# A change to a kernel

A Trainium2 kernel in raw Bass. Each change is traced through the code before it is run; then its result is given, and at the end why.

## The inputs

The reference program's inputs, by name, type and shape:

~~~text
L0_attn_x: float32 [8, 256, 128]
L0_attn_wq_sem: float32 [128, 64]
L0_attn_wk_sem: float32 [128, 64]
L0_attn_wq_geo: float32 [128, 64]
L0_attn_wk_geo: float32 [128, 64]
L0_attn_wv: float32 [128, 128]
L0_attn_wo: float32 [128, 128]
L0_attn_k_sem_null: float32 [64]
L0_attn_k_geo_null: float32 [64]
L0_attn_v_null: float32 [128]
L0_ffn_attn_norm_w: float32 [128]
L0_ffn_ffn_norm_w: float32 [128]
L0_ffn_qkv_w: float32 [128, 1536]
L0_ffn_qkv_b: float32 [1536]
L0_ffn_proj_w: float32 [1024, 128]
L0_ffn_proj_b: float32 [128]
L0_ffn_attn_sink: float32 [16]
L0_ffn_gate_w: float32 [128, 32]
L0_ffn_gate_b: float32 [32]
L0_ffn_W_up: float32 [32, 128, 256]
L0_ffn_W_down: float32 [32, 128, 128]
~~~

## The kernel

This version passes the check below. Parts that the changes do not touch are left out, as marked.

~~~python
import math
from contextlib import ExitStack
import numpy as np
import concourse.bass as bass
from concourse import mybir
ACT = mybir.ActivationFunctionType
ALU = mybir.AluOpType
AX = mybir.AxisListType
F32 = mybir.dt.float32
F32R = mybir.dt.float32r
BF16 = mybir.dt.bfloat16
U32 = mybir.dt.uint32
I32 = mybir.dt.int32
BATCH, T, D = 8, 256, 128
P = 128
TILES = BATCH * T // P
TOKENS = BATCH * T
H = 16
G = 4
KV, DH = 4, 64
QB = H * DH // P
# ... lines 22 to 24 left out
E, TOPK, DFF = 32, 4, 128
# ... lines 26 to 28 left out
ROUNDS = BATCH // 2
UNITS = 2 * 2 * 4
REGION = TOKENS + 4 * P
GROUP = 4
NGROUPS = 24
NBLOCKS = GROUP * NGROUPS
# ... lines 35 to 46 stand in the diff
W_PROJ = W_V + KV * DH
W_GATE = W_PROJ + QB * D
# ... lines 49 to 58 left out
T_ID = 8 * T
T_HEAD = T_ID + P
T_IOTA = T_HEAD + H
T_CID = T_IOTA + E
T_PART = T_CID + NBLOCKS
T_BASE = T_PART + 1
T_IOTA16 = T_BASE + E
T_ONE = T_IOTA16 + TILES
T_END = T_ONE + P
B_ID, B_M0, B_M1 = 0, P, P + 512
B_BEFORE = P + 1024
B_UPTO = B_BEFORE + P
B_ONE = B_UPTO + P
B_BASE = B_ONE + P
B_END = B_BASE + E
def shape_constants():
# ... lines 75 to 83 left out
    ffn = rotary(angle, DH ** -0.5, -sign) + rotary(angle, 1.0, -sign)
# ... lines 85 to 91 left out
    iota = np.tile(np.arange(E, dtype=f32), (P, 1))
    blocks = np.tile(np.arange(NBLOCKS, dtype=f32), (P, 1))
    part = np.arange(P, dtype=f32)[:, None]
# ... lines 95 to 101 left out
    before = (query < key).astype(f32)
# ... lines 103 to 110 left out
    def at(self, name, value):
        return self.sems[name], value + self.past[name]
ATTENTION_SIGNALS = dict(
# ... lines 114 to 116 left out
    v_ready=(2, 2), null_ready=(0, 2), scores_full=(8, 8), rowmax=(8, 8), shift_ready=(8, 8), exp_done=(8, 8),
    pT_full=(8, 8), pT_ready=(8, 8), pT1_ready=(4, 4), yraw_ready=(8, 2), y_full=(0, 2), sink_shift=(2, 2),
# ... lines 119 to 128 stand in the diff
FRAME_US, SCORES_US = 5.2, 1.2
HOLD_US = dict(turn_x=(0.6, 1.0), rope=(1.6, 3.0), value=(0.6, 2.5), null=(0.4, 0.8), weigh=(1.0, 1.0), result=(0.3, 16.5),
               turn_p0=(0.65, 1.5), turn_p1=(0.65, 4.0), turn_r=(0.4, 2.5), project=(2.0, 1.0), turn_h=(0.4, 2.0),
# ... lines 132 to 143 stand in the diff
    def unit(self, lag):
        for k, s in self.now:
# ... lines 146 to 148 left out
class Layer:
    def __init__(self, ffn, signals):
        self.ffn, self.signals = ffn, signals
# ... lines 152 to 159 left out
        at = [-1, 0, 1, 2, 3, 4, 5, 6] if ffn else [4, 5, 5, 6, 6, 7, 7]
        self.slots = UNITS + (17 if ffn else 7)
        steps = [[] for _ in range(self.slots)]
        for lt in range(4):
# ... lines 164 to 175 left out
        self.now, self.until, self.last = 0.0, [0.0] * SIDE, [None] * SIDE
# ... lines 177 to 210 left out
    def step(self, frame, k, step, n):
# ... lines 212 to 220 left out
        owner, self.last[bank] = self.last[bank], freed
        return bank, owner
    def freed_by(self, k, b, kind, arg):
# ... lines 224 to 235 left out
        if kind == "project":
            return "x1_ready", 4 * k + arg + 1
        if kind == "turn_h":
            return "h2T_ready", 4 * k + arg + 1
        if kind == "gate":
# ... lines 241 to 250 stand in the diff
        def sb(name, shape, dt=F32):
            return ctx.enter_context(nc.sbuf_tensor(name, shape, dt))
        def sem(name):
            return ctx.enter_context(nc.semaphore(name))
        ps = ctx.enter_context(nc.psum_tensor("ps", [P, 8, 512], F32))
        BANK_SIDE = 4
        BANK_UP, BANK_XT, BANK_HT, BANK_Y = 0, 4, 5, 6
        xr = sb("xr", [P, TILES * D])
        tb = sb("tb", [P, T_END])
        mk = sb("mk", [P, B_END], BF16)
# ... lines 261 to 264 left out
        ident = tb[:, T_ID:T_ID + P]
        head_mask = tb[:, T_HEAD:T_HEAD + H]
        iota = tb[:, T_IOTA:T_IOTA + E]
# ... lines 268 to 270 left out
        nothing = sb("nothing", [P, BLANK])
# ... lines 272 to 306 left out
        x1 = sb("x1", [P, D])
        junk = sb("junk", [P, D])
# ... lines 309 to 322 stand in the diff
        wtop = sb("wtop", [P, TILES, TOPK])
        picks = sb("picks", [P, TOPK, E])
        rsum = sb("rsum", [P, 1])
        minus_one = sb("minus_one", [P, 1])
        pairs = sb("pairs", [P, 2, E])
# ... lines 328 to 339 stand in the diff
        short_by = sb("short_by", [E, 2])
        step_of = sb("step_of", [E, 2])
        nb = sb("nb", [E, P], BF16)
        chosen = sb("chosen", [E, 2, NBLOCKS])
        region_row = sb("region_row", [P, NBLOCKS])
        block_rows = sb("block_rows", [P, NBLOCKS], I32)
        block_w = sb("block_w", [P, NBLOCKS], I32)
        vz = shared[:, 2 * H * T:2 * H * T + 4 * H * 32].rearrange("p (s c h w) -> p s c h w", s=2, c=2, h=H)
        weights = shared
# ... lines 349 to 355 stand in the diff
        ey = yraw[:, :, :].rearrange("p a b -> p (a b)").rearrange("p (s g d) -> p s g d", s=YSLOTS, g=GROUP)
        loaded_first = sem("loaded_first")
        loaded_second = sem("loaded_second")
        loaded_third = sem("loaded_third")
# ... lines 360 to 366 stand in the diff
        stored = sem("stored")
# ... lines 368 to 375 stand in the diff
                                                 for s in ffn_sems}))]
        moe = [Signals(expert_sems, {s: 0 for s in expert_sems}), Signals(expert_sems, EXPERT_SIGNALS)]
# ... lines 378 to 392 left out
        def take(L, steps, front_step, tail_step):
            for k, (ahead, kind, arg), use in steps:
                misc = side_of(L, use)
# ... lines 396 to 414 left out
        def norms_at(L, f, slot, before):
            if not L.ffn:
                yield from ahead_at(L.plan[f], before)
            elif (f - slot) % 8 == 0 and 1 < (f - slot) // 8 + 1 < BATCH:
# ... lines 419 to 429 stand in the diff
            return 2 * (i - 1) if i else QB
# ... lines 431 to 444 left out
        block = ctx.enter_context(nc.Block())
        @block.sync
        def _(sp):
# ... lines 448 to 474 left out
            sp.wait_ge(permuted, 128)
            load(wm[:, M_O:M_END], by_half, loaded_third)
            load(null_v[:, :], null_by_half, loaded_third)
            def attention(L):
# ... lines 479 to 485 stand in the diff
                            .then_inc(pads_zero, 16)
                S = L.signals
                def swap_pairs(b, i):
                    sp.wait_ge(*S.at("sine_ready", L.ropes * b + i + 1))
                    if later(b):
                        sp.wait_ge(*S.at(f"summed{third(i)}", 16 * b))
# ... lines 492 to 497 stand in the diff
                    sp.wait_ge(*S.at("rT_ready", tile + 1))
                    if later(k) or lt > 1:
                        sp.wait_ge(*S.at(f"r_loaded{par}", (32 if L.ffn else 16) * turn))
                    if L.ffn:
                        sp.dma_start(turned[par], rT[:, par, 0:P]).then_inc(S[f"rT_stored{par}"], 16)
# ... lines 503 to 529 left out
                def body():
                    for f, frame in enumerate(L.plan):
# ... lines 532 to 536 left out
                        for kk, lt in at_slot(frame, [4 * lt + 5 + (lt < 3 or not L.ffn) for lt in range(4)]):
                            store_rows(kk, lt)
                            if not L.ffn:
# ... lines 540 to 545 stand in the diff
                body()
            def experts(number):
                S = moe[number]
                L = layers[2 * number]
                for n in range(4):
# ... lines 551 to 574 stand in the diff
                sp.dma_start(out[b].rearrange("(t p) d -> p t d", p=P),
                             xr[:, b * T:(b + 1) * T].rearrange("p (t d) -> p t d", d=D)).then_inc(stored, 16)
            sp.wait_ge(stored, 16 * BATCH)
        @block.tensor
        def _(pe):
            pe.wait_ge(loaded_first, 16 * LOADS[0])
            pe.wait_ge(prep, 11)
            def attention(L):
# ... lines 583 to 611 left out
                def tail_step(k, misc, use, kind, arg):
# ... lines 613 to 620 left out
                    elif kind == "project":
                        pe.wait_ge(*S.at("yT_ready", tile + 1))
                        blocks = QB if L.ffn else 1
                        for n in range(blocks):
                            w = wf[:, W_PROJ + n * D:W_PROJ + (n + 1) * D] if L.ffn else wm[:, M_O:M_O + D]
                            last = pe.matmul(misc[:, 0:D], yT[:, n * P:(n + 1) * P], w,
# ... lines 627 to 633 stand in the diff
                    elif kind == "place":
                        pe.wait_ge(*S.at("pick_ready", tile + 1))
                        pe.matmul(misc[:, 0:E], mk[:, B_BEFORE:B_BEFORE + P], picked[:, :], start=True, stop=False)
# ... lines 637 to 639 left out
                def ffn_scores(k, s, half):
# ... lines 641 to 654 left out
                    for n in range(2):
                        for side in range(2):
                            rows = slice(DH * side, DH * side + DH)
# ... lines 658 to 746 left out
            def experts(number):
                S = moe[number]
# ... lines 749 to 778 stand in the diff
                    if g >= 2:
                        pe.wait_ge(*S.at("h_ready", g - 1))
                    for b in range(GROUP):
# ... lines 782 to 823 left out
        def _(dve):
            for sems in (ffn_sems, mid_sems):
                for name in PRIMED:
# ... lines 827 to 832 stand in the diff
            for a in range(2):
                dve.tensor_scalar(neg_sink[:, 8 * a:8 * a + 8].rearrange("p (b s n) -> p b s n", b=2, s=2),
                                  sinks[:, a, :, :, :], -1.0, None, ALU.mult).then_inc(prep, 1)
            for side in range(2):
                for n in range(2):
                    rows = slice(DH * side, DH * side + DH)
# ... lines 839 to 847 left out
            def attention(L):
# ... lines 849 to 935 left out
                    dve.tensor_copy(pT[:, s % 2, 0, :], ps[:, BANK_SIDE + L.turned[k, s][0][0], :]).then_inc(S["pT_ready"], 1)
# ... lines 937 to 951 left out
                def tail_step(k, misc, use, kind, arg):
# ... lines 953 to 961 left out
                        dve.wait_ge(*S.at("x1_ready", tile + 1))
                        dve.scalar_tensor_tensor(xt, x1[:, :], 0.5, xt, ALU.mult, ALU.add)
                    elif kind == "project":
                        dve.tensor_tensor(xt, misc[:, 0:D], xt, ALU.add).then_inc(S["x1_ready"], 1)
                    elif kind == "gate":
                        G0 = 5 * tile
                        dve.wait_ge(*S.at("place_step", 3 * tile))
# ... lines 969 to 973 left out
                        dve.tensor_scalar(ntop[:, :], top8[:, 0:1], -1.0, None, ALU.mult).then_inc(S["top_shift"], 1)
                        dve.max_index(out=idx[:, :], in_max=top8[:, :], in_values=gl[:, :])\
                            .then_inc(S["gate_step"], 1)
                        dve.wait_ge(*S.at("gate_step", G0 + 3))
                        dve.tensor_copy(idxf[:, :], idx[:, 0:TOPK]).then_inc(S["gate_step"], 1)
                        dve.wait_ge(*S.at("gate_step", G0 + 4))
                        shape = [P, TOPK, E]
                        dve.tensor_tensor(picks[:, :, :], iota.unsqueeze(1).broadcast_to(shape),
                                          idxf[:, :].unsqueeze(2).broadcast_to(shape), ALU.is_equal)\
                            .then_inc(S["gate_step"], 1)
# ... lines 984 to 1001 stand in the diff
                                dve.wait_ge(*S.at("combined", 8 * b + 2 * n + t - 1))
                            xt = xr[:, b * T + t * P:b * T + t * P + P]
                            w = wtop[:, 2 * b + t:2 * b + t + 1, n:n + 1].rearrange("p t k -> p (t k)")
                            dve.scalar_tensor_tensor(xt, answer[:, par, t, n, :], w, xt, ALU.mult, ALU.add)\
                                .then_inc(S["combined"], 1)
                    dve.wait_ge(*S.at("combined", 8 * b + 8))
                    dve.sem_inc(S["settled"], 1)
# ... lines 1009 to 1054 left out
            def experts(number):
                S = moe[number]
                count = ps[0:E, BANK_XT, 0:2 * NBLOCKS].rearrange("e (n c) -> e n c", n=2)
# ... lines 1058 to 1063 stand in the diff
                                  tb[0:E, T_IOTA16:T_IOTA16 + TILES].unsqueeze(1).broadcast_to([E, 2, TILES]), ALU.is_gt)\
                    .then_inc(S["nb_step"], 1)
                dve.wait_ge(*S.at("nb_step", 1))
                dve.tensor_reduce(nb_two[:, :], nb_more[:, :, :], AX.X, ALU.add).then_inc(S["nb_step"], 1)
                dve.wait_ge(*S.at("nb_step", 2))
                dve.tensor_copy(nb[:, :], nb_two[:, 0:1].broadcast_to([E, P])).then_inc(S["nb_step"], 1)
                dve.scalar_tensor_tensor(short_by[:, :], nb_two[:, :], float(-P),
                                         count[:, :, 0:1].rearrange("e n c -> e (n c)"), ALU.mult, ALU.add)\
                    .then_inc(S["nb_step"], 1)
# ... lines 1073 to 1079 left out
                dve.tensor_tensor(chosen[:, 0, :], block[0:E, :], end, ALU.is_ge).then_inc(S["end_step"], 1)
                dve.wait_ge(*S.at("end_step", 1))
                dve.wait_ge(*S.at("nb_step", 6))
                dve.tensor_scalar(chosen[:, 1, :], chosen[:, 0, :], step_of[:, 1:2], None, ALU.mult)\
                    .then_inc(S["end_step"], 1)
                dve.wait_ge(*S.at("end_step", 2))
                dve.tensor_scalar(chosen[0:1, 1, :], chosen[0:1, 1, :], short_by[0:1, 0:1], float(P), ALU.add, ALU.add)\
                    .then_inc(S["end_step"], 1)
                dve.wait_ge(*S.at("plan_full", 1))
                dve.scalar_tensor_tensor(region_row[:, :], block, float(P), plan[:, 1, :], ALU.mult, ALU.add)\
                    .then_inc(S["plan_step"], 1)
                dve.tensor_scalar(block_w[:, :], plan[:, 0, :], float(E - 1), float(EW), ALU.min, ALU.mult)\
                    .then_inc(S["plan_step"], 1)
# ... lines 1093 to 1104 stand in the diff
                        dve.wait_ge(*S.at("h_full", g - 1))
                    up = ps[:, BANK_UP + 2 * (g % 2):BANK_UP + 2 * (g % 2) + 2, :]\
# ... lines 1107 to 1109 left out
                def copy_h(g):
                    dve.wait_ge(*S.at("h_full", g + 1))
                    if g >= 2:
# ... lines 1113 to 1153 stand in the diff
                                if n:
                                    dve.wait_ge(tail_step, 8 * b + 2 * n + t - 1)
# ... lines 1156 to 1161 left out
        def _(act):
# ... lines 1163 to 1219 left out
                        act.wait_ge(*S.at("x1_ready", tile + 1))
# ... lines 1221 to 1227 left out
                        act.wait_ge(*S.at("top_shift", tile + 1))
# ... lines 1229 to 1252 left out
            def experts(number):
# ... lines 1254 to 1260 left out
                def silu(g):
# ... lines 1262 to 1264 left out
                    up = ps[:, BANK_UP + 2 * (g % 2):BANK_UP + 2 * (g % 2) + 2, :]\
                        .rearrange("p a (b f) -> p (a b) f", b=2)
                    act.activation(sg[:, g % 2, :, :], up[:, :, DFF:2 * DFF], ACT.Silu).then_inc(S["sg_ready"], 1)
# ... lines 1268 to 1274 stand in the diff
                copy_x(1)
                silu(0)
                for g in range(NGROUPS + 1):
# ... lines 1278 to 1281 left out
                    if g >= 1:
                        copy_y(g - 1)
# ... lines 1284 to 1290 stand in the diff
                S = L.signals
                def front_step(b, par, misc, use, kind, i):
                    if kind == "rope" and not L.ffn:
                        pool.wait_ge(*S.at("rot_ready", 2 * (L.ropes * b + i) + 2))
                        if later(b):
                            pool.wait_ge(*S.at("scores_full", 8 * (b - 1)))
# ... lines 1297 to 1316 left out
                def spread_keys(b, par, g):
                    pool.wait_ge(*S.at("kT_ready", b + 1))
                    shape = [P, 4, T]
# ... lines 1320 to 1333 left out
                def rms_norm(k, lt):
                    tile = 4 * k + lt
                    pool.wait_ge(*S.at("square_ready", tile + 1))
                    pool.tensor_tensor(msq_eps[:, :], msq[:, :], eps[:, :], ALU.add).then_inc(S["rms_step"], 1)
                    pool.wait_ge(*S.at("rms_step", 2 * tile + 1))
                    pool.tensor_tensor(rms[:, :], msq_eps[:, :], minus_half[:, 0:1], ALU.pow)\
                        .then_inc(S["rms_step"], 1)
# ... lines 1341 to 1351 stand in the diff
                    pool.wait_ge(*S.at("gate_step", 5 * tile + 5))
                    pool.tensor_tensor(pairs[:, :, :], picks[:, 0:2, :], picks[:, 2:4, :], ALU.add)\
                        .then_inc(S["pick_step"], 1)
                    pool.wait_ge(*S.at("pick_step", step + 2))
                    if later(k) or lt > 0:
# ... lines 1357 to 1377 stand in the diff
                        row_out[:, lt, :], None).then_inc(S[f"sent{lt}"], 16)
                def normalise(k, lt):
# ... lines 1380 to 1384 left out
                    pool.wait_ge(*S.at("yraw_ready", UNITS * k + 4 * lt + 4 if L.ffn else tile + 1))
                    pool.wait_ge(*S.at("x1_ready", tile))
                    if not L.ffn:
                        pool.tensor_tensor(nully[:, :], spread[:, par, P:2 * P], null_v[:, 0:1].broadcast_to([P, P]), ALU.mult)\
                            .then_inc(S["null_step"], 1)
                        pool.wait_ge(*S.at("null_step", 2 * tile + 1))
# ... lines 1391 to 1406 stand in the diff
                if L.ffn:
# ... lines 1408 to 1411 left out
                else:
# ... lines 1413 to 1419 stand in the diff
                            normalise(kk, lt)
# ... lines 1421 to 1430 left out
                        if L.ffn:
# ... lines 1432 to 1441 left out
                            for kk, lt in at_slot(frame, [UNITS + 13]):
                                if kk == ROUNDS - 1:
                                    for n in range(TOPK):
                                        send(kk, 2, n)
                        if not L.ffn:
# ... lines 1447 to 1485 stand in the diff
    from concourse.bass_utils import run_bass_kernel_spmd
# ... lines 1487 to 1504 left out
    rows = np.concatenate([bias[nqk:], a["ffn_proj_b"], a["ffn_attn_sink"], a["ffn_gate_b"], a["attn_v_null"]])[None, :]
# ... lines 1506 to 1518 left out
~~~

## The check

Each version is built for the chip and then run in the instruction-level simulator with its race detector on. The run must end, and the outputs must be finite and agree with the reference within bounds. A version can fail by a data race, a semaphore race, a deadlock, NaN or inf, wrong values, a read of memory that it has not written, or a refusal by the build. The simulator fills memory that was never written with NaN and refuses most reads of bytes that still belong to an earlier tile. The race detector takes semaphore waits and drains, with what follows from them, as order. Queue order serves between TensorE's matmuls and transposes, except in the row-tile case below; on another engine it does not order a compute instruction's write after an earlier compute instruction's read, whatever the distance. It also counts as data races, when nothing orders them, two engines on one PSUM bank and 32-partition quadrant, reads included; two matmuls from different row tiles of one tiling mode into one bank and quadrant; and two Pool instructions in which different Q7 cores both read or both write the same 16 partitions, the cores being counted from each operand's start partition. A wait on an engine's compute instruction covers its earlier compute instructions. Most reads of SBUF or PSUM bytes last written under another tensor's name are refused, padding included.

## Change 1, to the kernel above

~~~diff
--- before.py
+++ after.py
@@ -35,12 +35,12 @@
 assert TOKENS * TOPK // P + E - 1 <= NBLOCKS
 XROWS = E * REGION + 2 * P
 NO_ROWS = E * REGION + P
-STRIPE = P * D
+RW = D + 8
+STRIPE = P * RW
 BLANK = 8 * D
 EW = 2 * DFF + D
 XSLOTS = 7
 YSLOTS = 4
-BY_POOL = 2
 RING = 4
 W_QK, W_V = 0, (QB + KB) * P
 W_SKIP = (QB + KB) * P
@@ -119,10 +119,10 @@
     sink_exp=(2, 2), denom=(2, 2), rinv_ready=(2, 2), null_step=(0, 4), rT_ready=(2, 2), rT_stored0=(16, 16), rT_stored1=(16, 16),
     r_loaded0=(32, 16), r_loaded1=(32, 16), yT_ready=(2, 2), vz_zero=(0, 1),
     base_ready=(1, 0), x1_ready=(2, 2), square_ready=(2, 0), rms_step=(4, 0), h2_ready=(2, 0), h2T_ready=(2, 0),
-    gate_step=(10, 0), pick_step=(8, 0), pick_ready=(2, 0), picked=(2, 0), place_step=(6, 0),
-    top_shift=(2, 0), top_exp=(2, 0), sent0=(32, 0), sent1=(32, 0), sent2=(32, 0), sent3=(32, 0), placed=(2, 0),
-    gathered0=(0, 64), gathered1=(0, 64), combined=(0, 8), settled=(0, 1), )
-PRIMED = ("exp_done", "pT_ready", "pT1_ready", "yraw_ready", "scores_full", "x1_ready", "place_step", "picked", "placed")
+    gate_step=(10, 0), pick_step=(6, 0), pick_ready=(2, 0), picked=(2, 0), place_step=(6, 0),
+    top_shift=(2, 0), top_exp=(2, 0), sent0=(32, 0), sent1=(32, 0), sent2=(32, 0), sent3=(32, 0), coded=(2, 0),
+    gathered0=(0, 8), gathered1=(0, 8), combined=(0, 8), settled=(0, 1), )
+PRIMED = ("exp_done", "pT_ready", "pT1_ready", "yraw_ready", "scores_full", "x1_ready", "place_step", "picked")
 def primed(name):
     return int(name in PRIMED)
 SIDE = 4
@@ -132,12 +132,11 @@
                gate=(0.3, 0.8), place=(0.3, 0.8))
 SLOT_TURNS = [len(range(n, NGROUPS, XSLOTS)) for n in range(XSLOTS)]
 EXPERT_SIGNALS = dict(
-    w_loaded=16 * E, count_full=1, nb_step=6, end_full=1, end_step=3, plan_full=1, plan_step=5,
-    **{f"x_loaded{n}": 16 * (GROUP - BY_POOL) * SLOT_TURNS[n] for n in range(XSLOTS)},
-    **{f"x_pooled{n}": 16 * BY_POOL * SLOT_TURNS[n] for n in range(XSLOTS)},
+    w_loaded=16 * E, count_full=1, nb_step=6, end_full=1, end_step=3, plan_full=1, plan_step=3, own_ready=1,
+    **{f"x_loaded{n}": 16 * GROUP * SLOT_TURNS[n] for n in range(XSLOTS)},
     x_full=NGROUPS, xT_ready=NGROUPS, up_full=NGROUPS, sg_ready=NGROUPS, h_ready=NGROUPS, h_full=NGROUPS,
     hT_ready=NGROUPS, y_full=NGROUPS, y_ready=NGROUPS,
-    **{f"y_stored{n}": 16 * (NGROUPS // YSLOTS) for n in range(YSLOTS)}, at_step=12, at_ready=4)
+    **{f"y_stored{n}": 16 * NGROUPS // YSLOTS * GROUP for n in range(YSLOTS)}, at_step=3 * NGROUPS, at_ready=NGROUPS)
 class Frame:
     def __init__(self, now, steps, weigh):
         self.now, self.steps, self.weigh = now, steps, weigh
@@ -241,10 +240,10 @@
             return "gate_step", 5 * (4 * k + arg) + 1
         return "place_step", 3 * (4 * k + arg) + 1
 def build(nc, x, table, masks, ffn_w, mid_w, columns, rows, w_up, w_down, out):
-    routed = nc.dram_tensor("routed", (XROWS, D), F32).ap()
+    routed = nc.dram_tensor("routed", (XROWS, RW), F32).ap()
     by_half = nc.dram_tensor("by_half", (P, D), F32).ap()
     null_by_half = nc.dram_tensor("null_by_half", (P, 1), F32).ap()
-    answers = nc.dram_tensor("answers", (NBLOCKS * P, D), F32).ap()
+    answers = nc.dram_tensor("answers", (TOKENS * TOPK + NBLOCKS * P, D), F32).ap()
     turned = [nc.dram_tensor(f"turned_{n}", (H, P), F32).ap() for n in range(2)]
     turned_both = [nc.dram_tensor(f"turned_both_{n}", (H, VD, 2 * P), F32).ap() for n in range(2)]
     with ExitStack() as ctx:
@@ -309,14 +308,12 @@
         msq = sb("msq", [P, 1])
         msq_eps = sb("msq_eps", [P, 1])
         rms = sb("rms", [P, 1])
-        row_out = sb("row_out", [P, 4, D])
+        row_out = sb("row_out", [P, 4, RW])
         h2T = sb("h2T", [P, P])
         gl = sb("gl", [P, E])
         top8 = sb("top8", [P, 8])
         idx = sb("idx", [P, 8], U32)
         idxf = sb("idxf", [P, TOPK])
-        experts_of = sb("experts_of", [P, TILES, TOPK])
-        place_of = sb("place_of", [P, TILES, TOPK])
         ntop = sb("ntop", [P, 1])
         etop = sb("etop", [P, TOPK])
         esum = sb("esum", [P, 1])
@@ -328,12 +325,12 @@
         picked = sb("picked", [P, E], BF16)
         earlier = sb("earlier", [P, E + 1], BF16)
         ranks = sb("ranks", [P, TOPK, E])
-        place = sb("place", [P, TOPK])
         row_at = sb("row_at", [P, 4, TOPK], U32)
-        first_at = sb("first_at", [P, E])
-        matched = sb("matched", [P, 4 * TOPK, E])
-        moved = sb("moved", [P, 4 * TOPK])
-        answer_at = sb("answer_at", [P, TILES, TOPK], U32)
+        own_row = sb("own_row", [P, NBLOCKS, 1 + TOPK])
+        slot_of = sb("slot_of", [P, NBLOCKS, 1 + TOPK])
+        matched = sb("matched", [P, GROUP, 1 + TOPK])
+        slot = sb("slot", [P, GROUP])
+        answer_at = sb("answer_at", [P, NGROUPS, GROUP], U32)
         answer = swapped[:, 0:4, :].rearrange("p a b -> p (a b)").rearrange("p (s t k d) -> p s t k d", s=2, t=2, k=TOPK)
         nb_more = sb("nb_more", [E, 2, TILES])
         nb_two = sb("nb_two", [E, 2])
@@ -349,7 +346,7 @@
         by_expert = shared[:, :].rearrange("p (e f) -> p e f", e=E)
         last_answers = shared[:, 0:TILES * TOPK * D].rearrange("p (t k d) -> p t k d", t=TILES, k=TOPK)
         queries = qT[:, :, :, :].rearrange("p a b c -> p (a b c)")
-        rows_in = queries[:, 0:XSLOTS * GROUP * D].rearrange("p (s g d) -> p s g d", s=XSLOTS, g=GROUP)
+        rows_in = queries[:, 0:XSLOTS * GROUP * RW].rearrange("p (s g d) -> p s g d", s=XSLOTS, g=GROUP)
         probs = prob[:, :, :, :].rearrange("p a b c -> p (a b c)")
         eT, sg, eh, ehT = (probs[:, 1024 * n:1024 * (n + 1)].rearrange("p (s g d) -> p s g d", s=2, g=GROUP)
                            for n in range(4))
@@ -360,7 +357,8 @@
         cleared = sem("cleared")
         permuted = sem("permuted")
         pads_zero = sem("pads_zero")
-        tail_gathered = [sem(f"tail_gathered{n}") for n in range(RING, TILES)]
+        slots_named = sem("slots_named")
+        tail_loaded = [sem(f"tail_loaded{n}") for n in range(BATCH)]
         tail_step = sem("tail_step")
         prep = sem("prep")
         phase_done = sem("phase_done")
@@ -368,8 +366,6 @@
         mid_sems = {s: sem(f"mid_{s}") for s, n in ATTENTION_SIGNALS.items() if n[1]}
         ffn_sems = {s: sem(f"ffn_{s}") for s, n in ATTENTION_SIGNALS.items() if n[0]}
         expert_sems = {s: sem(f"expert_{s}") for s in EXPERT_SIGNALS}
-        tail_gathered = [ffn_sems[f"sent{n}"] for n in range(RING)] + tail_gathered
-        at_rest = [2 * BATCH * ATTENTION_SIGNALS[f"sent{n}"][0] for n in range(RING)] + [0] * (TILES - RING)
         layers = [Layer(True, Signals(ffn_sems, {s: primed(s) for s in ffn_sems})),
                   Layer(False, Signals(mid_sems, {s: primed(s) for s in mid_sems})),
                   Layer(True, Signals(ffn_sems, {s: primed(s) + int(BATCH * ATTENTION_SIGNALS[s][0])
@@ -419,11 +415,8 @@
                 yield (f - slot) // 8 + 1, (f - slot) // 8 % 2 ^ 1
         def fetches_at(frame):
             for k, s in frame.now:
-                if k < ROUNDS - 1:
-                    if s < 8:
-                        yield 2 * k + 2, 0, s
-                    elif s < 16:
-                        yield 2 * k + 3, 1, s - 8
+                if k < ROUNDS - 1 and s in (0, 8):
+                    yield 2 * k + 2 + s // 8, s // 8
         def third(i):
             return (i + 1) // 2
         def block_of(i):
@@ -479,7 +472,7 @@
                 if L.ffn:
                     if L is layers[0]:
                         sp.dma_start(routed[NO_ROWS:XROWS, :].rearrange("(p r) d -> p (r d)", p=P),
-                                     nothing[:, 0:D]).then_inc(pads_zero, 16)
+                                     nothing[:, 0:RW]).then_inc(pads_zero, 16)
                         ahead = routed[0:E * REGION, :].rearrange("(e r) d -> e (r d)", e=E)[:, 0:STRIPE]
                         sp.dma_start(ahead.rearrange("e (c n) -> e c n", n=BLANK),
                                      nothing[0:E, :].unsqueeze(1).broadcast_to([E, STRIPE // BLANK, BLANK]))\
@@ -492,6 +485,10 @@
                     for n in range(2):
                         sp.dma_start(swapped[n:P:2, i, :], rot_b[1 - n:P:2, i, :])\
                             .then_inc(S[f"swapped{third(i)}"], 16)
+                def fetch(c, par):
+                    sp.dma_start(answer[:, par, :, :, :].rearrange("p t k d -> p t (k d)"),
+                                 answers[2 * P * TOPK * c:2 * P * TOPK * (c + 1), :]
+                                 .rearrange("(t p k) d -> p t (k d)", t=2, k=TOPK)).then_inc(S[f"gathered{par}"], 16)
                 def store_rows(k, lt):
                     tile, par = 4 * k + lt, lt % 2
                     turn = 2 * k + lt // 2
@@ -540,6 +537,15 @@
                                 spread_rows(kk, lt)
                         if L.ffn and 8 <= f < 8 + E:
                             load_experts((f - 8) // 2 * 2, f % 2)
+                        if not L.ffn:
+                            for c, par in fetches_at(frame):
+                                sp.wait_ge(*S.at("combined", 8 * (c - 1)))
+                                fetch(c, par)
+                if not L.ffn:
+                    for n in range(YSLOTS):
+                        sp.wait_ge(*moe[0].at(f"y_stored{n}", 16 * NGROUPS // YSLOTS * GROUP))
+                    for par in range(2):
+                        fetch(par, par)
                 if L.ffn:
                     for i in range(L.ropes):
                         swap_pairs(0, i)
@@ -551,24 +557,24 @@
                     sp.wait_ge(*L.signals.at(f"sent{n}", BATCH * 32))
                 sp.wait_ge(pads_zero, 32)
                 sp.wait_ge(*S.at("plan_step", 3))
-                def store(g):
-                    sp.wait_ge(*S.at("y_ready", g + 1))
-                    sp.dma_start(answers[P * GROUP * g:P * GROUP * (g + 1), :].rearrange("(b p) d -> p b d", p=P),
-                                 ey[:, g % YSLOTS, :, :]).then_inc(S[f"y_stored{g % YSLOTS}"], 16)
                 for g in range(NGROUPS):
-                    blocks = range(BY_POOL, GROUP)
                     rows = [sp.value_load(block_rows[0:1, GROUP * g + b:GROUP * g + b + 1], min_val=0,
-                                          max_val=XROWS - P) for b in blocks]
+                                          max_val=XROWS - P) for b in range(GROUP)]
                     if g >= XSLOTS:
                         sp.wait_ge(*S.at("x_full", g - XSLOTS + 1))
-                    for b, at in zip(blocks, rows):
+                        sp.wait_ge(*S.at("at_ready", g - XSLOTS + 1))
+                    for b, at in enumerate(rows):
                         sp.dma_start(rows_in[:, g % XSLOTS, b, :], routed[bass.ds(at, P), :])\
                             .then_inc(S[f"x_loaded{g % XSLOTS}"], 16)
-                    if g >= XSLOTS:
-                        store(g - XSLOTS)
-                for g in range(NGROUPS - XSLOTS, NGROUPS):
-                    store(g)
-            sp.wait_ge(cleared, 1)
+                if number:
+                    sp.wait_ge(*S.at("y_full", NGROUPS))
+                    for n in range(YSLOTS):
+                        sp.wait_ge(*S.at(f"y_stored{n}", 16 * NGROUPS // YSLOTS * GROUP))
+                    for c in range(BATCH):
+                        sp.dma_start(last_answers[:, 2 * c:2 * c + 2, :, :].rearrange("p t k d -> p t (k d)"),
+                                     answers[2 * P * TOPK * c:2 * P * TOPK * (c + 1), :]
+                                     .rearrange("(t p k) d -> p t (k d)", t=2, k=TOPK)).then_inc(tail_loaded[c], 16)
+            sp.wait_ge(cleared, 3)
             program(sp, attention, experts)
             for b in range(BATCH):
                 sp.wait_ge(tail_step, 8 * (b + 1))
@@ -627,7 +633,7 @@
                                              start=(n == 0), stop=(n == blocks - 1))
                     elif kind == "turn_h":
                         pe.wait_ge(*S.at("h2_ready", tile + 1))
-                        last = pe.transpose(misc[:, 0:P], row_out[:, lt, :], ident)
+                        last = pe.transpose(misc[:, 0:P], row_out[:, lt, 0:D], ident)
                     elif kind == "gate":
                         pe.wait_ge(*S.at("h2T_ready", tile + 1))
                         last = pe.matmul(misc[:, 0:E], h2T[:, :], wf[:, W_GATE:W_GATE + E], start=True, stop=True)
@@ -749,30 +755,26 @@
                 ones = tb[0:E, T_ONE:T_ONE + P]
                 pe.wait_ge(*layers[2 * number].signals.at("picked", TILES))
                 for n in range(2):
-                    pe.matmul(ps[0:E, BANK_XT, n * NBLOCKS:(n + 1) * NBLOCKS], earlier[:, n:n + E],
-                              mk[:, B_ONE:B_ONE + NBLOCKS], start=True, stop=True)
-                pe.matmul(ps[:, BANK_Y + 1, E:2 * E], mk[:, B_ONE:B_ONE + P], earlier[:, 0:E],
-                          start=True, stop=True).then_inc(S["count_full"], 1)
+                    last = pe.matmul(ps[0:E, BANK_XT, n * NBLOCKS:(n + 1) * NBLOCKS], earlier[:, n:n + E],
+                                     mk[:, B_ONE:B_ONE + NBLOCKS], start=True, stop=True)
+                last.then_inc(S["count_full"], 1)
                 pe.wait_ge(*S.at("nb_step", 3))
                 pe.matmul(ps[0:E, BANK_HT, 0:NBLOCKS], mk[0:E, B_UPTO:B_UPTO + E], nb[:, 0:NBLOCKS],
-                          start=True, stop=True)
-                pe.matmul(ps[:, BANK_Y + 1, 0:E], nb[:, :], mk[0:E, B_UPTO:B_UPTO + E],
                           start=True, stop=True).then_inc(S["end_full"], 1)
                 pe.wait_ge(*S.at("end_step", 3))
                 pe.matmul(ps[:, BANK_Y, 0:2 * NBLOCKS], ones, chosen[:, :, :].rearrange("e a b -> e (a b)"),
                           start=True, stop=True).then_inc(S["plan_full"], 1)
-                pe.wait_ge(*S.at("plan_step", 5))
+                pe.wait_ge(*S.at("plan_step", 3))
                 pe.wait_ge(*S.at("w_loaded", 16 * E))
                 def offset(g, b):
                     c = GROUP * g + b
                     return pe.value_load(block_w[0:1, c:c + 1], min_val=0, max_val=(E - 1) * EW)
                 def turn_rows(g):
-                    pe.wait_ge(*S.at(f"x_loaded{g % XSLOTS}", 16 * (GROUP - BY_POOL) * (g // XSLOTS + 1)))
-                    pe.wait_ge(*S.at(f"x_pooled{g % XSLOTS}", 16 * BY_POOL * (g // XSLOTS + 1)))
+                    pe.wait_ge(*S.at(f"x_loaded{g % XSLOTS}", 16 * GROUP * (g // XSLOTS + 1)))
                     if g >= 1:
                         pe.wait_ge(*S.at("xT_ready", g))
                     for b in range(GROUP):
-                        last = pe.transpose(ps[:, BANK_XT, b * P:(b + 1) * P], rows_in[:, g % XSLOTS, b, :], ident)
+                        last = pe.transpose(ps[:, BANK_XT, b * P:(b + 1) * P], rows_in[:, g % XSLOTS, b, 0:D], ident)
                     last.then_inc(S["x_full"], 1)
                 def ups(g, at, ahead):
                     pe.wait_ge(*S.at("xT_ready", g + 1))
@@ -827,6 +829,8 @@
                     if name in sems:
                         dve.sem_inc(sems[name], 1)
             dve.memset(nothing[:, :], 0.0).then_inc(cleared, 1)
+            dve.memset(row_out[:, :, :].rearrange("p t d -> p (t d)"), 0.0).then_inc(cleared, 1)
+            dve.memset(own_row[:, :, :].rearrange("p c n -> p (c n)"), 0.0).then_inc(cleared, 1)
             dve.memset(earlier[:, :], 0.0).then_inc(prep, 1)
             dve.wait_ge(loaded_first, 16 * LOADS[0])
             sinks = row[:, R_SINK:R_SINK + H].rearrange("p (a s b n) -> p a b s n", a=2, s=2, b=2)
@@ -984,18 +988,20 @@
                     elif kind == "place":
                         G0 = 3 * tile
                         shape = [P, TOPK, E]
-                        dve.wait_ge(*S.at("pick_step", 4 * tile + 4))
+                        dve.wait_ge(*S.at("pick_step", 3 * tile + 3))
                         dve.tensor_tensor(ranks[:, :, :], picks[:, :, :], misc[:, 0:E].unsqueeze(1).broadcast_to(shape),
                                           ALU.mult).then_inc(S["place_step"], 1)
                         dve.wait_ge(*S.at("place_step", G0 + 1))
-                        dve.wait_ge(*S.at("placed", tile))
-                        dve.tensor_reduce(place[:, :], ranks[:, :, :], AX.X, ALU.add).then_inc(S["place_step"], 1)
-                        dve.wait_ge(*S.at("place_step", G0 + 2))
                         if later(k):
                             dve.wait_ge(*S.at(f"sent{lt}", 64 * k))
-                        dve.tensor_scalar(row_at[:, lt, :], place[:, :], float(P), None, ALU.add).then_inc(S["place_step"], 1)
+                        place = row_out[:, lt, D + 1:D + 1 + TOPK]
+                        dve.tensor_reduce(place, ranks[:, :, :], AX.X, ALU.add).then_inc(S["place_step"], 1)
+                        dve.tensor_scalar(row_out[:, lt, D:D + 1], tb[:, T_PART:T_PART + 1], float(TOPK),
+                                          float(TOPK * P * tile + 1), ALU.mult, ALU.add).then_inc(S["coded"], 1)
+                        dve.wait_ge(*S.at("place_step", G0 + 2))
+                        dve.tensor_scalar(row_at[:, lt, :], place, float(P), None, ALU.add).then_inc(S["place_step"], 1)
                 def combine(b, par):
-                    dve.wait_ge(*S.at(f"gathered{par}", 64 * (b - par) + 128))
+                    dve.wait_ge(*S.at(f"gathered{par}", 8 * (b - par) + 16))
                     for n in range(TOPK):
                         for t in range(2):
                             if n:
@@ -1058,6 +1064,15 @@
                 end = ps[0:E, BANK_HT, 0:NBLOCKS]
                 plan = ps[:, BANK_Y, 0:2 * NBLOCKS].rearrange("p (a b) -> p a b", a=2)
                 block = tb[:, T_CID:T_CID + NBLOCKS]
+                if number == 0:
+                    spare = slot_of[:, :, 0:1].rearrange("p c o -> p (c o)")
+                    dve.tensor_copy(slot_of[:, :, 1:1 + TOPK],
+                                    iota[:, 0:TOPK].unsqueeze(1).broadcast_to([P, NBLOCKS, TOPK])).then_inc(slots_named, 1)
+                    dve.tensor_scalar(spare, block, float(P), float(TOKENS * TOPK + 1), ALU.mult, ALU.add)\
+                        .then_inc(slots_named, 1)
+                    dve.wait_ge(slots_named, 2)
+                    dve.tensor_scalar(spare, spare, tb[:, T_PART:T_PART + 1], None, ALU.add).then_inc(slots_named, 1)
+                    dve.wait_ge(slots_named, 3)
                 dve.wait_ge(*S.at("count_full", 1))
                 dve.memset(earlier[:, :], 0.0)
                 dve.tensor_tensor(nb_more[:, :, :], count[:, :, 0:TILES],
@@ -1093,12 +1108,8 @@
                 dve.wait_ge(*S.at("plan_step", 1))
                 dve.tensor_scalar(block_rows[:, :], region_row[:, :], float(NO_ROWS), None, ALU.min)\
                     .then_inc(S["plan_step"], 1)
-                dve.scalar_tensor_tensor(first_at[:, :], ps[:, BANK_Y + 1, 0:E], float(P),
-                                         tb[:, T_BASE:T_BASE + E], ALU.mult, ALU.subtract)\
-                    .then_inc(S["plan_step"], 1)
-                dve.wait_ge(*S.at("plan_step", 4))
-                dve.tensor_tensor(first_at[:, :], first_at[:, :], ps[:, BANK_Y + 1, E:2 * E], ALU.subtract)\
-                    .then_inc(S["plan_step"], 1)
+                dve.tensor_scalar(own_row[:, :, 1:1 + TOPK], region_row[:, :].unsqueeze(2).broadcast_to([P, NBLOCKS, TOPK]),
+                                  tb[:, T_PART:T_PART + 1], float(-P), ALU.add, ALU.add).then_inc(S["own_ready"], 1)
                 def gated(g):
                     dve.wait_ge(*S.at("sg_ready", g + 1))
                     if g >= 2:
@@ -1113,41 +1124,41 @@
                         dve.wait_ge(*S.at("y_full", g - 1))
                     dve.tensor_copy(ehT[:, g % 2, :, :], ps[:, BANK_HT, :].rearrange("p (b d) -> p b d", b=GROUP))\
                         .then_inc(S["hT_ready"], 1)
-                def find_answers(q, step):
-                    tiles = slice(4 * q, 4 * q + 4)
-                    shape = [P, 4 * TOPK, E]
+                def find_answers(g, step):
+                    told = rows_in[:, g % XSLOTS, :, D:D + 1 + TOPK]
                     if step == 0:
-                        if q:
-                            dve.wait_ge(*S.at("at_step", 3 * q))
-                        mine = experts_of[:, tiles, :].rearrange("p t k -> p (t k)")
-                        dve.tensor_tensor(matched[:, :, :], iota.unsqueeze(1).broadcast_to(shape),
-                                          mine.unsqueeze(2).broadcast_to(shape), ALU.is_equal)\
+                        dve.wait_ge(*S.at(f"x_loaded{g % XSLOTS}", 16 * GROUP * (g // XSLOTS + 1)))
+                        if g == 0:
+                            dve.wait_ge(*S.at("own_ready", 1))
+                        else:
+                            dve.wait_ge(*S.at("at_step", 3 * g))
+                        dve.tensor_tensor(matched[:, :, :], told, own_row[:, GROUP * g:GROUP * (g + 1), :], ALU.is_equal)\
                             .then_inc(S["at_step"], 1)
                     elif step == 1:
-                        dve.wait_ge(*S.at("at_step", 3 * q + 1))
+                        dve.wait_ge(*S.at("at_step", 3 * g + 1))
                         dve.tensor_tensor(matched[:, :, :], matched[:, :, :],
-                                          first_at[:, :].unsqueeze(1).broadcast_to(shape), ALU.mult)\
+                                          slot_of[:, GROUP * g:GROUP * (g + 1), :], ALU.mult)\
                             .then_inc(S["at_step"], 1)
                     elif step == 2:
-                        dve.wait_ge(*S.at("at_step", 3 * q + 2))
-                        if q:
-                            dve.wait_ge(*S.at("at_ready", q))
-                        dve.tensor_reduce(moved[:, :], matched[:, :, :], AX.X, ALU.add).then_inc(S["at_step"], 1)
+                        dve.wait_ge(*S.at("at_step", 3 * g + 2))
+                        if g:
+                            dve.wait_ge(*S.at("at_ready", g))
+                        dve.tensor_reduce(slot[:, :], matched[:, :, :], AX.X, ALU.add).then_inc(S["at_step"], 1)
                     else:
-                        dve.wait_ge(*S.at("at_step", 3 * q + 3))
-                        dve.wait_ge(*layers[2 * number].signals.at("placed", TILES))
-                        dve.tensor_tensor(answer_at[:, tiles, :].rearrange("p t k -> p (t k)"),
-                                          place_of[:, tiles, :].rearrange("p t k -> p (t k)"), moved[:, :], ALU.add)\
+                        dve.wait_ge(*S.at("at_step", 3 * g + 3))
+                        dve.scalar_tensor_tensor(answer_at[:, g, :], slot[:, :], -1.0,
+                                                 told[:, :, 0:1].rearrange("p b o -> p (b o)"), ALU.add, ALU.add)\
                             .then_inc(S["at_ready"], 1)
                 for g in range(NGROUPS):
                     gated(g)
-                    if 4 <= g < 20:
-                        find_answers((g - 4) // 4, (g - 4) % 4)
+                    find_answers(g, 0)
+                    find_answers(g, 1)
                     copy_h(g)
+                    find_answers(g, 2)
+                    find_answers(g, 3)
                 if number:
                     for b in range(BATCH):
-                        for t in range(2):
-                            dve.wait_ge(tail_gathered[2 * b + t], at_rest[2 * b + t] + 16 * TOPK)
+                        dve.wait_ge(tail_loaded[b], 16)
                         for n in range(TOPK):
                             for t in range(2):
                                 tile = 2 * b + t
@@ -1268,7 +1279,7 @@
                 def copy_y(g):
                     act.wait_ge(*S.at("y_full", g + 1))
                     if g >= YSLOTS:
-                        act.wait_ge(*S.at(f"y_stored{g % YSLOTS}", 16 * (g // YSLOTS)))
+                        act.wait_ge(*S.at(f"y_stored{g % YSLOTS}", 16 * GROUP * (g // YSLOTS)))
                     act.activation(ey[:, g % YSLOTS, :, :], ps[:, BANK_Y + g % 2, :].rearrange("p (b d) -> p b d", b=GROUP),
                                    ACT.Copy, scale=0.5).then_inc(S["y_ready"], 1)
                 copy_x(0)
@@ -1284,7 +1295,7 @@
             program(act, attention, experts)
         @block.gpsimd
         def _(pool):
-            pool.wait_ge(cleared, 1)
+            pool.wait_ge(cleared, 3)
             pool.wait_ge(loaded_first, 16 * LOADS[0])
             pool.wait_ge(prep, 11)
             def attention(L):
@@ -1341,11 +1352,11 @@
                     pool.wait_ge(*S.at("rms_step", 2 * tile + 2))
                     if later(k):
                         pool.wait_ge(*S.at(f"sent{lt}", 64 * k))
-                    pool.tensor_tensor(row_out[:, lt, :], x1[:, :], rms[:, 0:1].broadcast_to([P, D]), ALU.mult)\
+                    pool.tensor_tensor(row_out[:, lt, 0:D], x1[:, :], rms[:, 0:1].broadcast_to([P, D]), ALU.mult)\
                         .then_inc(S["h2_ready"], 1)
                 def pick(k, lt):
                     tile = 4 * k + lt
-                    step = 4 * tile
+                    step = 3 * tile
                     pool.wait_ge(*S.at("top_exp", tile + 1))
                     pool.tensor_tensor(rsum[:, :], esum[:, :], minus_one[:, :], ALU.pow)\
                         .then_inc(S["pick_step"], 1)
@@ -1357,21 +1368,18 @@
                         pool.wait_ge(*S.at("picked", tile))
                     pool.tensor_tensor(picked[:, :], pairs[:, 0, :], pairs[:, 1, :], ALU.add)\
                         .then_inc(S["pick_ready"], 1)
-                    pool.tensor_copy(experts_of[:, tile:tile + 1, :].rearrange("p t k -> p (t k)"), idxf[:, :])\
-                        .then_inc(S["pick_step"], 1)
                     pool.tensor_tensor(wtop[:, tile:tile + 1, :].rearrange("p t k -> p (t k)"), etop[:, :],
                                        rsum[:, 0:1].broadcast_to([P, TOPK]), ALU.mult).then_inc(S["pick_step"], 1)
                 def account(k, lt):
                     tile = 4 * k + lt
                     pool.wait_ge(*S.at("place_step", 3 * tile + 3))
                     pool.wait_ge(*S.at("pick_ready", tile + 1))
-                    pool.wait_ge(*S.at("pick_step", 4 * tile + 4))
+                    pool.wait_ge(*S.at("pick_step", 3 * tile + 3))
+                    pool.wait_ge(*S.at("coded", tile + 1))
                     pool.wait_ge(*S.at("h2_ready", tile + 1))
                     if L is layers[0] and tile == 0:
                         pool.wait_ge(pads_zero, 32)
                     pool.tensor_tensor(earlier[:, 0:E], earlier[:, 0:E], picked[:, :], ALU.add).then_inc(S["picked"], 1)
-                    pool.tensor_copy(place_of[:, tile:tile + 1, :].rearrange("p t k -> p (t k)"), place[:, :])\
-                        .then_inc(S["placed"], 1)
                 def send(k, lt, n):
                     pool.indirect_dma_start(
                         routed, bass.IndirectOffsetOnAxis(row_at[:, lt, n:n + 1], 0),
@@ -1391,16 +1399,6 @@
                         pool.tensor_tensor(y, y, nully[:, :], ALU.add).then_inc(S["null_step"], 1)
                         pool.wait_ge(*S.at("null_step", 2 * tile + 2))
                     pool.tensor_tensor(yT[:, 0:n], y, r, ALU.mult).then_inc(S["yT_ready"], 1)
-                def fetch(c, par, part):
-                    for j in part:
-                        t, n = j // TOPK, j % TOPK
-                        pool.indirect_dma_start(answer[:, par, t, n, :], None, answers,
-                                                bass.IndirectOffsetOnAxis(answer_at[:, 2 * c + t, n:n + 1], 0)).then_inc(S[f"gathered{par}"], 16)
-                if not L.ffn:
-                    for n in range(YSLOTS):
-                        pool.wait_ge(*moe[0].at(f"y_stored{n}", 16 * (NGROUPS // YSLOTS)))
-                    pool.wait_ge(*moe[0].at("at_ready", 4))
-                    fetch(0, 0, range(8))
                 root(0)
                 if L.ffn:
                     residual_base(0, 0)
@@ -1413,7 +1411,6 @@
                     first_front(L, front_step)
                     for g in range(G):
                         spread_keys(0, 0, g)
-                        fetch(1, 1, range(2 * g, 2 * g + 2))
                 def body():
                     for f, frame in enumerate(L.plan):
                         for kk, lt in at_slot(frame, [4 * lt + 9 for lt in range(4)]):
@@ -1447,39 +1444,17 @@
                             for g in range(G):
                                 for b, par in ahead_at(frame, 5 + g):
                                     spread_keys(b, par, g)
-                            for c, par, j in fetches_at(frame):
-                                if j == 0:
-                                    pool.wait_ge(*S.at("combined", 8 * (c - 1)))
-                                fetch(c, par, (j,))
                 if L is layers[0]:
                     pool.wait_ge(loaded_second, 16 * LOADS[1])
                 body()
             def experts(number):
                 S = moe[number]
-                L = layers[2 * number]
-                for n in range(4):
-                    pool.wait_ge(*L.signals.at(f"sent{n}", BATCH * 32))
-                pool.wait_ge(pads_zero, 32)
-                pool.wait_ge(*S.at("plan_step", 3))
                 for g in range(NGROUPS):
-                    for b in range(BY_POOL):
-                        c = GROUP * g + b
-                        if g >= XSLOTS and b == 0:
-                            pool.wait_ge(*S.at("x_full", g - XSLOTS + 1))
-                        at = pool.value_load(block_rows[0:1, c:c + 1], min_val=0, max_val=XROWS - P)
-                        pool.dma_start(rows_in[:, g % XSLOTS, b, :], routed[bass.ds(at, P), :])\
-                            .then_inc(S[f"x_pooled{g % XSLOTS}"], 16)
-                if number:
-                    for n in range(YSLOTS):
-                        pool.wait_ge(*S.at(f"y_stored{n}", 16 * (NGROUPS // YSLOTS)))
-                    pool.wait_ge(*S.at("at_ready", 4))
-                    pool.wait_ge(*S.at("y_full", NGROUPS))
-                    for tile in range(TILES):
-                        for n in range(TOPK):
-                            pool.indirect_dma_start(
-                                last_answers[:, tile, n, :], None, answers,
-                                bass.IndirectOffsetOnAxis(answer_at[:, tile, n:n + 1], 0))\
-                                .then_inc(tail_gathered[tile], 16)
+                    pool.wait_ge(*S.at("at_ready", g + 1))
+                    pool.wait_ge(*S.at("y_ready", g + 1))
+                    for b in range(GROUP):
+                        pool.indirect_dma_start(answers, bass.IndirectOffsetOnAxis(answer_at[:, g, b:b + 1], 0),
+                                                ey[:, g % YSLOTS, b, :], None).then_inc(S[f"y_stored{g % YSLOTS}"], 16)
             program(pool, attention, experts)
 def kernel(**inputs):
     import concourse.bacc as bacc
~~~

### Trace

**Step 1: the diff, hunk by hunk.**
- Constants: rows of `routed` widen to RW = 136; STRIPE = 128*136 = 17408; BY_POOL goes.
- Signals: pick_step 6, `placed` out, `coded` in, gathered 8, plan_step 3, own_ready 1, x_loaded counts four DMAs, y_stored = 16*24//4*4 = 384, at_step 72, at_ready 24.
- DRAM: `answers` gets 8192 + 12288 rows.
- SBUF: row_out is [P,4,136]; own_row, slot_of, slot are new; matched and answer_at are resized; experts_of, place_of, place, first_at, moved are gone. rows_in takes 7*4*136 = 3808 floats of qT.
- Semaphores: slots_named and tail_loaded replace tail_gathered.
- fetches_at and fetch: one plain SP DMA per batch.
- SP experts: loads all four blocks, stores nothing, reads the tail. `cleared` becomes 3.
- PE: two matmuls into bank 7 go; waits shrink.
- DVE: two memsets; places and code go into row_out; slot_of, own_row and a per-group find_answers.
- ACT: the y_stored wait is multiplied by GROUP.
- Pool: pick, account, fetch removal, indirect scatter of ey.

**Step 2: shapes and space.** 17408/1024 = 17 exactly, so the `ahead` rearrange splits. `nothing[:, 0:RW]` is [128,136], and NO_ROWS to XROWS is 128 rows. Growth is 1920+1920+128+128 = 4096 B, plus 16 for slot. Removed: 256+256+16+128+64, and matched falls from 2048 to 80 B. Net is about 1.4 KB. The qT declaration is left out; its views grow by only 224 floats.

**Step 3: is the widened row fully written?** The memset of row_out covers all 136 columns with `.then_inc(cleared, 1)`. Pool waits `cleared, 3` before it writes 0:D. DVE later writes D and D+1..D+4 after `pick_step 3*tile+3`, which Pool raises after that wait, so memset and rewrite are ordered. Columns D+5..D+7 stay 0. `send` reads the row after account's waits on place_step, h2_ready and coded.

**Step 4: reuse of row_out.** For k=1, lt=0 DVE waits sent0 at 64: four sends of 16 from k=0. Both the reduce and the code write stand after that wait. row_at waits G0+2 for the reduce, and the earlier scatter using row_at is covered by the same sent wait. `ranks` for the next tile follows the G0+2 wait. The removed `placed` wait guarded the old `place` buffer, which no longer exists.

**Step 5: counts in pick.** rsum, pairs, wtop give three, times two tiles is 6. step = 3*tile; the wait `step + 2` still covers pairs. Tile 15 ends at 48 = 8*6. coded reaches 16 = 8*2, is unprimed, and is waited at tile+1.

**Step 6: does the match find the right answer row?** A real row at place r sits in routed row r+P. region_row + p names the routed row; own_row[1..4] = region_row + p - P = r, so exactly the column n whose expert this is matches. slot = n, the code is 512*tile + 4p + 1, and the result is 512*tile + 4p + n. All values are exact in fp32.

**Step 7: pad rows.** Could their place of 0 match falsely? Rows ahead of expert 0 give own_row = r - 128, negative; other experts give at least REGION - P. Only routed row P gives 0, and it is loaded only as expert 0's first real row, since the shortfall puts padding in front. Code 0 equals own_row[0] = 0, so the slot is 8193 + 128*block + p and the answer row is 8192 + 128*block + p. The largest is 8192+12287, the last row. Unused blocks are read at NO_ROWS, where rows are zero. Indices inside each scatter are unique, which the Trainium skill's page "DMA: Bandwidth & Descriptors" requires of a scatter.

**Step 8: constants for the match.** slot_of: the copy and the spare write raise slots_named to 2; the in-place add follows the wait at 2, and 3 is waited. own_row follows plan_step 1; find_answers(0,0) waits own_ready. Its memset column is ordered before by the Pool chain of Step 3. In the second pass its rewriting follows the at_step waits of the first.

**Step 9: expert loop.** g=0: SP loads four blocks, x_loaded0 = 64; PE and DVE wait 64. g=7 reuses slot 0: SP waits x_full 1 and at_ready 1; at_ready follows both reads of `told`. Every waiter at 64 has therefore passed before the next increment. g=21 is slot 0's fourth turn, 256. matched is guarded by at_step 3g, slot by at_ready g. DVE, ending group g, needs through PE's `turn_rows(g + 2)` the loads up to g+2, and SP's load of g+2 waits only for x_full and at_ready g-4, so no cycle forms.

**Step 10: ey.** Pool waits at_ready g+1 and y_ready g+1, then issues four scatters. ACT at g=4 waits y_stored0 = 64, the full count of group 0; at g=20 it waits 320. The last total is 384. The same DMA page warns about semaphores shared by DMAs in flight; only full totals are waited here.

**Step 11: PE's removed matmuls.** count_full now follows the second matmul, the last reader of `earlier` before DVE clears it. plan_step 3 follows both reads of `plan`; bank 7 has no reader until y. own_row reads SBUF only.

**Step 12: Pool's lost waits before the mid layer.** Which writes relied on its y_stored wait? Pool now leaves experts after y_ready 24, hence after y_full 24, so weight, row and probability reads are complete. Only ey scatters can remain open. SP waits all four y_stored at 384 before fetch(0,0), and combine(0) waits gathered0 16. The mid layer's attention works on xr after combine, so writes to yraw lie behind it. The exact call of combine is in left-out lines.

**Step 13: fetches.** Source row 1024c + 512t + 4p + k agrees with Step 6 for tile 2c+t. gathered0: b=0 waits 16, b=2 waits 32, b=6 waits 64 = 8*8. c=2 waits combined 8, freeing parity 0; c=7 at k=2, s=8 waits 48, batches 0 to 5. Could SP block DVE? Each wait asks only for combine(c-2), whose data SP issued two batches earlier.

**Step 14: tail.** SP waits y_full 24 and y_stored 384 before overwriting `shared`; each batch has its own tail_loaded at 16. All 8192 answer rows were written, since each (token, n) occurs in one block. The out store still waits tail_step.

**Step 15: operands.** told is [P,4,5] against own_row [P,4,5]. The strided `(b o)` merge has the form already used on count. Offsets are uint32 [P,1], issued from Pool. No Pool operand lies in PSUM.

**Step 16: weighing.** No fault follows from the printed lines. The riskiest access is the scatter from ey, whose reuse no longer has a Pool wait; `y_stored` at 384 on SP followed by gathered0 closes it, with ACT's `16 * GROUP * (g // YSLOTS)` inside the loop. Residual risk lies in the unseen qT size and mid-layer frame order. The forecast is a pass.

Verdict before the run: it passes the check (chance of passing: 77 in 100).

### Result

The version passed the check.

## Why change 1 passed

A near version failed with a data race:

~~~text
RaceCondition: Single-core race (core 0)
WRITE(answers) without proper synchronization with prior op WRITE(answers) that updates expert_y_stored0 to 16, but this WRITE only waited on expert_y_stored0 >= 0. Both are SDMA packets (numbered per (queue, engine) ring, over the whole run, in the order their producers registered them): prior is packet #88 on SWDGE queue 0 (qPoolDynamic) engine 0; current is packet #90 on SWDGE queue 0 (qPoolDynamic) engine 0: same ring (engine 0), but no packet from #88 up to (not including) #90 carries DMB or WB, and a bit on the later packet itself orders nothing before it. Remedy: DMB or WB on the earlie [cut]
[cut]
~~~

From that version to this one:

~~~diff
--- before.py
+++ after.py
@@ -244,5 +244,5 @@
     by_half = nc.dram_tensor("by_half", (P, D), F32).ap()
     null_by_half = nc.dram_tensor("null_by_half", (P, 1), F32).ap()
-    answers = nc.dram_tensor("answers", (TOKENS * TOPK + P, D), F32).ap()
+    answers = nc.dram_tensor("answers", (TOKENS * TOPK + NBLOCKS * P, D), F32).ap()
     turned = [nc.dram_tensor(f"turned_{n}", (H, P), F32).ap() for n in range(2)]
     turned_both = [nc.dram_tensor(f"turned_both_{n}", (H, VD, 2 * P), F32).ap() for n in range(2)]
@@ -328,5 +328,5 @@
         row_at = sb("row_at", [P, 4, TOPK], U32)
         own_row = sb("own_row", [P, NBLOCKS, 1 + TOPK])
-        slot_of = sb("slot_of", [P, 1 + TOPK])
+        slot_of = sb("slot_of", [P, NBLOCKS, 1 + TOPK])
         matched = sb("matched", [P, GROUP, 1 + TOPK])
         slot = sb("slot", [P, GROUP])
@@ -1066,8 +1066,12 @@
                 block = tb[:, T_CID:T_CID + NBLOCKS]
                 if number == 0:
-                    dve.tensor_copy(slot_of[:, 1:1 + TOPK], iota[:, 0:TOPK]).then_inc(slots_named, 1)
-                    dve.tensor_scalar(slot_of[:, 0:1], tb[:, T_PART:T_PART + 1], float(TOKENS * TOPK + 1), None, ALU.add)\
+                    spare = slot_of[:, :, 0:1].rearrange("p c o -> p (c o)")
+                    dve.tensor_copy(slot_of[:, :, 1:1 + TOPK],
+                                    iota[:, 0:TOPK].unsqueeze(1).broadcast_to([P, NBLOCKS, TOPK])).then_inc(slots_named, 1)
+                    dve.tensor_scalar(spare, block, float(P), float(TOKENS * TOPK + 1), ALU.mult, ALU.add)\
                         .then_inc(slots_named, 1)
                     dve.wait_ge(slots_named, 2)
+                    dve.tensor_scalar(spare, spare, tb[:, T_PART:T_PART + 1], None, ALU.add).then_inc(slots_named, 1)
+                    dve.wait_ge(slots_named, 3)
                 dve.wait_ge(*S.at("count_full", 1))
                 dve.memset(earlier[:, :], 0.0)
@@ -1134,5 +1138,5 @@
                         dve.wait_ge(*S.at("at_step", 3 * g + 1))
                         dve.tensor_tensor(matched[:, :, :], matched[:, :, :],
-                                          slot_of[:, :].unsqueeze(1).broadcast_to([P, GROUP, 1 + TOPK]), ALU.mult)\
+                                          slot_of[:, GROUP * g:GROUP * (g + 1), :], ALU.mult)\
                             .then_inc(S["at_step"], 1)
                     elif step == 2:
~~~

The weak place is where padding rows' results go. Each `indirect_dma_start(answers, ...)` scatters one block, and Pool issues four per group with no wait between them.

A padding row has code 0, matches `own_row` column 0, and takes `slot_of` column 0. That column is now `block` times P, plus 8193, plus p. With the `-1.0` in the last step the target is 8192 + 128·block + p, so no two blocks share a spare row, and `NBLOCKS * P` spare rows reach 20479. Real rows go to 512·tile + 4p + n, each used once.

The near version had `slot_of` of `[P, 1 + TOPK]` and P spare rows: every block's padding on lane p went to 8192 + p. The message names two writes of `answers`, the prior raising `expert_y_stored0` to 16, the later having waited only for 0. The pair is likely group 0's first scatter and a later one of that group; it is not named. Both were on one ring with no barrier between.

The message gives the deciding rule: sharing a ring does not order two writes. The Trainium skill's DMA page agrees: the completion semaphore is the order. On a chip the clash would likely be harmless, since `fetch` and the tail read only rows below 8192 (not run).

The trace in hindsight. The forecast was right. Step 7 decided it: "8192 + 128*block + p" recounts correctly, up to 8192 + 12287 = 20479, and gives each block its own spare rows. It tested uniqueness only "inside each scatter", though, and never asked whether two unwaited scatters may hit one row, which is the near version's fault. Step 14's "each (token, n) occurs in one block" supplies the other half for real rows. Step 16 put the main risk on `ey` reuse instead.

Steps 6 and 7 rest partly on left-out lines for how places and `step_of` are formed, step 12 on the unseen `combine` calls, and step 2 on the unseen size of `qT`. The pass settles those doubts for the simulator.

To carry over. When several indirect scatters into one DRAM tensor are in flight with no completion wait between them, check that their target rows are distinct across the scatters as well as inside each, dummy rows for padding included.
